# Output combination stage: a longer PSUM ring and a finer-grained last chunk

A Trainium2 kernel in raw Bass, reviewed for correctness before it was run.

## The reference

~~~python
import numpy as np
import jax
import jax.numpy as jnp
def _softmax(x, axis=-1):
    return jax.nn.softmax(x, axis=axis)
def _gelu(x):
    return jax.nn.gelu(x, approximate=True)
def _silu(x):
    return jax.nn.silu(x)
def _sigmoid(x):
    return jax.nn.sigmoid(x)
def _layernorm(x, axis=-1, eps=1e-05):
    m = jnp.mean(x, axis=axis, keepdims=True)
    v = jnp.var(x, axis=axis, keepdims=True)
    return (x - m) / jnp.sqrt(v + eps)
def _scatter_add(tgt, idx, src, axis=0):
    return tgt.at[idx].add(src)
def _segment_sum(src, seg, n):
    return jax.ops.segment_sum(src, seg, n)
kernel_name = 'mk_conv_preact_d1_conv_nchw256_r2_446599'
def setup_inputs(seed: int=0):
    np.random.seed(seed)
    _w = jnp.asarray
    def _rec_inputs():
        import jax
        import jax.numpy as jnp
        _gk = jax.random.key(seed)
        x = 7.22e-05 + 1 * jax.random.normal(jax.random.fold_in(_gk, 1), (8, 128, 32, 32), jnp.float32)
        return x
    x = _rec_inputs()
    def _L0_conv_setup():
        import jax, jax.numpy as jnp
        import numpy as np
        from jax import lax
        B, C, H, W = (8, 128, 32, 32)
        def _conv1d(x, w, b):
            y = lax.conv_general_dilated(x, w, (1,), ((1, 1),), dimension_numbers=('NCH', 'OIH', 'NCH'))
            return y + b[None, :, None]
        def _gru_step(x, h, wih, whh):
            gi = x @ wih.T
            gh = h @ whh.T
            ir, iz, i_n = jnp.split(gi, 3, axis=-1)
            hr, hz, h_n = jnp.split(gh, 3, axis=-1)
            r = jax.nn.sigmoid(ir + hr)
            z = jax.nn.sigmoid(iz + hz)
            n = jnp.tanh(i_n + r * h_n)
            return (1.0 - z) * n + z * h
        def _direction(xs, wih, whh, cw, cb):
            T, b, c, L = xs.shape
            def step(h, xr):
                xi = xr.transpose(0, 2, 1).reshape(b * L, c)
                out = _gru_step(xi, h, wih, whh)
                ctx = out.reshape(b, L, c).transpose(0, 2, 1)
                h_new = jnp.tanh(_conv1d(ctx, cw, cb)).transpose(0, 2, 1).reshape(b * L, c)
                return (h_new, ctx)
            h0 = jnp.zeros((b * L, c), xs.dtype)
            _, ctxs = lax.scan(step, h0, xs)
            return ctxs
        key = jax.random.key(seed)
        ks = jax.random.split(key, 20)
        s = 1.0 / np.sqrt(C)
        d = {'x': jax.random.normal(ks[0], (B, C, H, W), jnp.float32)}
        names = ['d', 'u', 'l', 'r']
        for i, nm in enumerate(names):
            d[f'wih_{nm}'] = jax.random.normal(ks[1 + 4 * i], (3 * C, C), jnp.float32) * s
            d[f'whh_{nm}'] = jax.random.normal(ks[2 + 4 * i], (3 * C, C), jnp.float32) * s
            d[f'cw_{nm}'] = jax.random.normal(ks[3 + 4 * i], (C, C, 3), jnp.float32) * s
            d[f'cb_{nm}'] = jnp.zeros((C,), jnp.float32)
        d['w_comb'] = jax.random.normal(ks[17], (C, 4 * C), jnp.float32) * (1.0 / np.sqrt(4 * C))
        d['b_comb'] = jnp.zeros((C,), jnp.float32)
        return d
    _L0_conv_all = _L0_conv_setup()
    _L0_conv_in = {k: v for k, v in _L0_conv_all.items() if k in ('wih_d', 'whh_d', 'cw_d', 'cb_d', 'wih_u', 'whh_u', 'cw_u', 'cb_u', 'wih_l', 'whh_l', 'cw_l', 'cb_l', 'wih_r', 'whh_r', 'cw_r', 'cb_r', 'w_comb', 'b_comb')}
    del _L0_conv_all
    return {'x': x, 'L0_conv_wih_d': _L0_conv_in['wih_d'], 'L0_conv_whh_d': _L0_conv_in['whh_d'], 'L0_conv_cw_d': _L0_conv_in['cw_d'], 'L0_conv_cb_d': _L0_conv_in['cb_d'], 'L0_conv_wih_u': _L0_conv_in['wih_u'], 'L0_conv_whh_u': _L0_conv_in['whh_u'], 'L0_conv_cw_u': _L0_conv_in['cw_u'], 'L0_conv_cb_u': _L0_conv_in['cb_u'], 'L0_conv_wih_l': _L0_conv_in['wih_l'], 'L0_conv_whh_l': _L0_conv_in['whh_l'], 'L0_conv_cw_l': _L0_conv_in['cw_l'], 'L0_conv_cb_l': _L0_conv_in['cb_l'], 'L0_conv_wih_r': _L0_conv_in['wih_r'], 'L0_conv_whh_r': _L0_conv_in['whh_r'], 'L0_conv_cw_r': _L0_conv_in['cw_r'], 'L0_conv_cb_r': _L0_conv_in['cb_r'], 'L0_conv_w_comb': _L0_conv_in['w_comb'], 'L0_conv_b_comb': _L0_conv_in['b_comb']}
def reference(x, L0_conv_wih_d, L0_conv_whh_d, L0_conv_cw_d, L0_conv_cb_d, L0_conv_wih_u, L0_conv_whh_u, L0_conv_cw_u, L0_conv_cb_u, L0_conv_wih_l, L0_conv_whh_l, L0_conv_cw_l, L0_conv_cb_l, L0_conv_wih_r, L0_conv_whh_r, L0_conv_cw_r, L0_conv_cb_r, L0_conv_w_comb, L0_conv_b_comb):
    import jax
    import jax.numpy as jnp
    def _L0_conv_ref(x, wih_d, whh_d, cw_d, cb_d, wih_u, whh_u, cw_u, cb_u, wih_l, whh_l, cw_l, cb_l, wih_r, whh_r, cw_r, cb_r, w_comb, b_comb):
        import jax, jax.numpy as jnp
        import numpy as np
        from jax import lax
        B, C, H, W = (8, 128, 32, 32)
        def _conv1d(x, w, b):
            y = lax.conv_general_dilated(x, w, (1,), ((1, 1),), dimension_numbers=('NCH', 'OIH', 'NCH'))
            return y + b[None, :, None]
        def _gru_step(x, h, wih, whh):
            gi = x @ wih.T
            gh = h @ whh.T
            ir, iz, i_n = jnp.split(gi, 3, axis=-1)
            hr, hz, h_n = jnp.split(gh, 3, axis=-1)
            r = jax.nn.sigmoid(ir + hr)
            z = jax.nn.sigmoid(iz + hz)
            n = jnp.tanh(i_n + r * h_n)
            return (1.0 - z) * n + z * h
        def _direction(xs, wih, whh, cw, cb):
            T, b, c, L = xs.shape
            def step(h, xr):
                xi = xr.transpose(0, 2, 1).reshape(b * L, c)
                out = _gru_step(xi, h, wih, whh)
                ctx = out.reshape(b, L, c).transpose(0, 2, 1)
                h_new = jnp.tanh(_conv1d(ctx, cw, cb)).transpose(0, 2, 1).reshape(b * L, c)
                return (h_new, ctx)
            h0 = jnp.zeros((b * L, c), xs.dtype)
            _, ctxs = lax.scan(step, h0, xs)
            return ctxs
        b, c, h, w = x.shape
        xs_h = x.transpose(2, 0, 1, 3)
        ctx_above = _direction(xs_h, wih_d, whh_d, cw_d, cb_d).transpose(1, 2, 0, 3)
        ctx_below = _direction(xs_h[::-1], wih_u, whh_u, cw_u, cb_u)[::-1].transpose(1, 2, 0, 3)
        xs_w = x.transpose(3, 0, 1, 2)
        _unused_left = _direction(xs_w, wih_l, whh_l, cw_l, cb_l)
        ctx_left = _direction(xs_w[::-1], wih_r, whh_r, cw_r, cb_r)[::-1].transpose(1, 2, 3, 0)
        ctx_right = jnp.zeros_like(ctx_left)
        context_map = jnp.concatenate([ctx_above, ctx_below, ctx_left, ctx_right], axis=1)
        out = jnp.einsum('bchw,oc->bohw', context_map, w_comb) + b_comb[None, :, None, None]
        return out
    def _gn(v, G=32, eps=1e-05):
        B_, C_, H_, W_ = v.shape
        g = v.reshape(B_, G, C_ // G, H_, W_)
        m = jnp.mean(g, axis=(2, 3, 4), keepdims=True)
        s = jnp.var(g, axis=(2, 3, 4), keepdims=True)
        return ((g - m) / jnp.sqrt(s + eps)).reshape(v.shape)
    def _ln_c(v, eps=1e-06):
        m = jnp.mean(v, axis=1, keepdims=True)
        s = jnp.var(v, axis=1, keepdims=True)
        return (v - m) / jnp.sqrt(s + eps)
    def _ln_t(v, eps=1e-05):
        m = jnp.mean(v, axis=-1, keepdims=True)
        s = jnp.var(v, axis=-1, keepdims=True)
        return (v - m) / jnp.sqrt(s + eps)
    def _to_tokens(v):
        B_, C_, H_, W_ = v.shape
        return v.reshape(B_, C_, H_ * W_).transpose(0, 2, 1)
    def _from_tokens(t, like):
        B_, C_, H_, W_ = like.shape
        return t.transpose(0, 2, 1).reshape(B_, C_, H_, W_)
    x = x + _L0_conv_ref(_gn(x), L0_conv_wih_d, L0_conv_whh_d, L0_conv_cw_d, L0_conv_cb_d, L0_conv_wih_u, L0_conv_whh_u, L0_conv_cw_u, L0_conv_cb_u, L0_conv_wih_l, L0_conv_whh_l, L0_conv_cw_l, L0_conv_cb_l, L0_conv_wih_r, L0_conv_whh_r, L0_conv_cw_r, L0_conv_cb_r, L0_conv_w_comb, L0_conv_b_comb)
    return x
_drawn_inputs = setup_inputs
def setup_inputs(seed=0):
    import zlib
    import numpy as np
    out = dict(_drawn_inputs(seed))
    spreads = {'L0_conv_cb_d': (0.0, 0.1),
     'L0_conv_cb_u': (0.0, 0.272),
     'L0_conv_cb_l': (0.0, 0.1),
     'L0_conv_cb_r': (0.0, 0.1),
     'L0_conv_b_comb': (0.0, 0.1)}
    factors = {}
    for name, (base, spread) in spreads.items():
        noise = np.random.default_rng([zlib.crc32(name.encode()), seed]).standard_normal(out[name].shape)
        drawn = base * np.exp(spread * noise) if base else spread * noise
        out[name] = jnp.asarray(drawn.astype(out[name].dtype))
    for name, factor in factors.items():
        out[name] = (out[name] * factor).astype(out[name].dtype)
    return out
~~~

## The kernel before

This version passed the check below.

Parts that the change does not touch are left out, as marked.

~~~python
import concourse.bass as bass
import concourse.mybir as mybir
B, C, H, W = 8, 128, 32, 32
GROUPS = 32
GROUP_C = C // GROUPS
LINE = W
STEPS = H
COLS = B * LINE
PAD = LINE + 2
SPACE = H * W
DIRS = 3
GATES = 3
TAPS = 3
DIR_BLOCKS = 2 * GATES + TAPS
BLOCKS = DIRS + DIRS * DIR_BLOCKS
SETS = 2 * DIRS + 1
EPS = 1e-5
ACT_SCALE = 512.0
W_TOP = 2.0 ** 14
LEAST_SUM = 2.0 ** -100
HI, LO = 0, 1
COMB = DIRS
OUT_COLS = 512
STAT_ROWS = OUT_COLS // W
STATS_B = SPACE // OUT_COLS
CHUNK_ROWS = OUT_COLS // (B * W)
CHUNKS = H // CHUNK_ROWS
STORE_CHUNKS = 2
STORE_ROWS = STORE_CHUNKS * CHUNK_ROWS
RING = 4
COMB_SET = SETS - 1
ACT_IMAGES = (1, 4)
ACT_NORMED = (5, 6, 7)
SET_GROUPS = ((0, 4), (4, SETS))
UNROLLED = 15
FRONT_WARM, CHAIN_WARM, LAST_WARM = 12, 4, 7
class Cells:
    def __init__(self, rows, cols):
        self.rows, self.cols = slice(*rows), slice(*cols)
    def meets(self, rows, cols):
        return (self.rows.start < rows.stop and rows.start < self.rows.stop
                and self.cols.start < cols.stop and cols.start < self.cols.stop)
def ring_pieces(i):
    lo, end, width = 2 * i, H - 2 * i, W - 2 * i
    columns = [Cells((lo, end), (col, col + 1)) for col in (width - 1, width - 2)]
    rows = [Cells((row, row + 1), (0, width - 2)) for row in (lo, end - 1, lo + 1, end - 2)]
    return columns + rows
RINGS = H // 4
FIRST_ROWS = [Cells((row, row + 1), (0, W)) for row in (0, H - 1, 1, H - 2)]
FIRST_COLS = [Cells((2, H - 2), (col, col + 1)) for col in (W - 1, W - 2)]
SECOND_RING = ring_pieces(1)
AHEAD_PIECES = FIRST_ROWS + FIRST_COLS + SECOND_RING[0:3]
def pieces_of_blocks():
    found = {(1, 1): SECOND_RING[3:4], (1, 2): SECOND_RING[4:5], (2, 0): SECOND_RING[5:6]}
# ... lines 55 to 58 left out
SPLIT_IN_BLOCK = pieces_of_blocks()
PIECES = AHEAD_PIECES + [cells for block in sorted(SPLIT_IN_BLOCK) for cells in SPLIT_IN_BLOCK[block]]
def pieces_until(rows, cols):
    return max(n + 1 for n, cells in enumerate(PIECES) if cells.meets(rows, cols))
POOL_UNITS = ("in 0", "rec 0", "conv 0", "in 1")
DVE_UNITS = ("conv 1", "rec 1", "in 2", "conv 2", "rec 2", "comb")
UNITS = POOL_UNITS + DVE_UNITS
COMB_BLOCK = UNROLLED - 1, 2
CORE_ON_ACT = {(1, 1): (5,), (1, 2): (6,), (2, 0): (7,)}
CORE_ON_DVE = {(1, 1): (0,), (1, 2): (1, 2), (2, 0): (3, 4)}
def build(nc, x_d, w_d, bias_d, out_d):
    from contextlib import ExitStack
    f32, f16, i32 = mybir.dt.float32, mybir.dt.float16, mybir.dt.int32
    ALU, ACT = mybir.AluOpType, mybir.ActivationFunctionType
    with ExitStack() as ctx:
        def sb(name, shape, dt):
            return ctx.enter_context(nc.sbuf_tensor(name, shape, dt))
        def sem(name):
            return ctx.enter_context(nc.semaphore(name))
        def per_dir(name):
            return [sem(f"{name}_{k}") for k in range(DIRS)]
        ctx_store = sb("ctx_store", [C, DIRS, STEPS, 2, PAD, B], f16)
        x_rows = sb("x_rows", [C, 2, H, W, B], f16)
        x32 = sb("x32", [C, B, H, W], f32)
        w_parts = sb("w_parts", [C, 2, BLOCKS, C], f16)
        rz = [sb(f"rz_{k}", [C, 2, COLS], f32) for k in range(DIRS)]
# ... lines 85 to 92 left out
        w_scale = sb("w_scale", [C, SETS], f32)
        descale = sb("descale", [C, SETS], f32)
        first_sigmoid = sb("first_sigmoid", [C, 1], f32)
        group_avg = sb("group_avg", [C, C], f32)
# ... lines 97 to 104 left out
        meanvar = sb("meanvar", [C, B, 2], f32)
        gmean = sb("gmean", [C, B], f32)
        dev = sb("dev", [C, B], f32)
        gvar = sb("gvar", [C, B], f32)
        minus_half = sb("minus_half", [C, B], f32)
        x_scale = sb("x_scale", [C, B], f32)
        x_shift = sb("x_shift", [C, B], f32)
        stored = ctx_store[:].rearrange("p k t a l b -> p (k t a l b)")
        half = STEPS // 2 * 2 * PAD * B
        x_norm = stored[:, half:half + 2 * B * SPACE].bitcast(f32) \
            .rearrange("p (e h w o) -> p e h w o", e=B // 2, h=H, o=2)
        w32 = stored[:, 4 * half:4 * half + 2 * BLOCKS * C].bitcast(f32).rearrange("p (n c) -> p n c", n=BLOCKS)
        w_scaled32 = stored[:, half // 2:half // 2 + 2 * len(POOL_UNITS) * GATES * C].bitcast(f32) \
            .rearrange("p (u c) -> p u c", u=len(POOL_UNITS))
        unused = x_rows[:].rearrange("p a h w b -> p a (h w b)")
        magnitudes = unused[:, LO, 0:2 * BLOCKS * C].bitcast(f32).rearrange("p (n c) -> p n c", n=BLOCKS)
        summed = unused[:, HI, :].bitcast(f32).rearrange("p (i h w) -> p i h w", i=2 * len(ACT_IMAGES), h=H)
        y_sb = x_rows[:].rearrange("p a h w b -> p (a h w b)").bitcast(f32) \
            .rearrange("p (n b s) -> p n b s", n=CHUNKS // STORE_CHUNKS, b=B)
        def bank(name):
            return ctx.enter_context(nc.psum_tensor(name, [C, 512], f32))
        rz_bank = [bank(f"rz_bank_{k}") for k in range(DIRS)]
        n_bank = [bank(f"n_bank_{k}") for k in range(DIRS)]
        conv_bank = [bank(f"conv_bank_{i}") for i in range(2)]
        y_bank = [rz_bank[0], n_bank[0], rz_bank[1], n_bank[1]]
        peak_bank = [conv_bank[0], n_bank[2]]
        avg_bank, var_bank = conv_bank[1], rz_bank[0]
        w_loaded = [sem(f"w_loaded_{k}") for k in range(DIRS + 1)]
        bias_loaded = sem("bias_loaded")
        x_loaded = [sem(f"x_loaded_{b}") for b in range(B)]
        pool_built = sem("pool_built")
        sides_zero = sem("sides_zero")
        stats_done = sem("stats_done")
        aggr_done = sem("aggr_done")
        act_stats = sem("act_stats")
        act_moments = sem("act_moments")
        mean_avg = sem("mean_avg")
        dve_chain = sem("dve_chain")
        spread_done = sem("spread_done")
        var_avg = sem("var_avg")
        var_eps = sem("var_eps")
        pow_done = sem("pow_done")
        x_factor = sem("x_factor")
        x_normed = sem("x_normed")
        x_normed_act = sem("x_normed_act")
        x_hi_done = sem("x_hi_done")
        x_lo_done = sem("x_lo_done")
        x_col_done = sem("x_col_done")
        sum_done = sem("sum_done")
# ... lines 154 to 171 left out
        ctx_lo_done = per_dir("ctx_lo_done")
        h_done = per_dir("h_done")
        h_hi_done = per_dir("h_hi_done")
        h_lo_done = per_dir("h_lo_done")
        y_ready = sem("y_ready")
        x_biased = sem("x_biased")
        y_summed = sem("y_summed")
        y_stored = sem("y_stored")
        def line(k, step):
            return step if k == 0 else step * -1 + (STEPS - 1)
        def lagged(t, j, lag):
            return (j - lag) % DIRS, t + (j - lag) // DIRS
        def exists(step, last=STEPS - 1):
            return not isinstance(step, int) or 0 <= step <= last
        def is_first(step):
            return isinstance(step, int) and step == 0
# ... lines 188 to 198 left out
        def ahead(eng, *operands):
            for x in operands:
# ... lines 201 to 204 left out
                else:
                    eng.compute_val(x)
        def context_lines(k, s, part):
            return ctx_store[:, k, line(k, s), part, :, :].rearrange("p l b -> p (l b)")
        def w_block(part, k, n):
            return w_parts[:, part, DIRS + k * DIR_BLOCKS + n, :]
        def gate_scale(k):
            return descale[:, 2 * k:2 * k + 1]
        def residual(c):
            return x32[:, :, c * CHUNK_ROWS:(c + 1) * CHUNK_ROWS, :].rearrange("p b h w -> p b (h w)")
        def conv_scale(k):
            return descale[:, 2 * k + 1:2 * k + 2]
        def edges(ap):
            return ap.rearrange("p (g r) w -> p g (r w)", r=4)[:, 0:H // 4:H // 4 - 1, :]
        def strip(ap):
            return ap[:, 4:H - 4, W - 4:W]
        def core(ap):
            return ap[:, 4:H - 4, 0:W - 4]
        def piece(ap, part, cells):
            if cells.rows.stop - cells.rows.start == 1:
                line_of = ap[:, part, cells.rows.start, cells.cols, :]
            else:
                line_of = ap[:, part, cells.rows, cells.cols.start, :]
            return line_of.rearrange("p l (e o) -> p e l o", o=2)
        def piece_in(ap, cells):
            if cells.rows.stop - cells.rows.start == 1:
                return ap[:, :, cells.rows.start, cells.cols, :]
            return ap[:, :, cells.rows, cells.cols.start, :]
        def unit_blocks(unit):
            kind, *k = UNITS[unit].split()
            if kind == "comb":
                return COMB_SET, 0, DIRS
            k = int(k[0])
            first = DIRS + k * DIR_BLOCKS + GATES * ("in", "rec", "conv").index(kind)
            return 2 * k + (kind == "conv"), first, first + GATES
        def merged(ap):
            return ap.rearrange("p n c -> p (n c)")
        block = ctx.enter_context(nc.Block())
        @block.sync
        def _(sp):
            def load_weights(k):
                lo, hi = (DIRS + k * DIR_BLOCKS, DIRS + (k + 1) * DIR_BLOCKS) if k != COMB else (0, DIRS)
                sp.dma_start(w32[:, lo:hi, :], w_d[:, lo * C:hi * C].rearrange("p (n c) -> p n c", c=C)) \
                    .then_inc(w_loaded[k], 16)
            load_weights(0)
            load_weights(1)
            for b in range(B):
                sp.dma_start(x32[:, b, :, :], x_d[b, :, :, :]).then_inc(x_loaded[b], 16)
            for k in (2, COMB):
                load_weights(k)
            sp.dma_start(biases[:], bias_d).then_inc(bias_loaded, 16)
            whole = CHUNKS // STORE_CHUNKS - 1
            for n in range(whole):
                sp.wait_ge(y_summed, STORE_CHUNKS * (n + 1))
                sp.dma_start(out_d[:, :, n * STORE_ROWS:(n + 1) * STORE_ROWS, :]
                             .rearrange("b c h w -> c b (h w)"), y_sb[:, n, :, :]) \
                    .then_inc(y_stored, 16)
            for part in range(STORE_CHUNKS):
                c = STORE_CHUNKS * whole + part
                sp.wait_ge(y_summed, c + 1)
                sp.dma_start(out_d[:, :, c * CHUNK_ROWS:(c + 1) * CHUNK_ROWS, :].rearrange("b c h w -> c b (h w)"),
                             y_sb[:, whole, :, part * CHUNK_ROWS * W:(part + 1) * CHUNK_ROWS * W]) \
                    .then_inc(y_stored, 16)
            sp.wait_ge(y_stored, 16 * (whole + STORE_CHUNKS))
        @block.gpsimd
        def _(pool):
            nc.gpsimd.memset(minus_half[:], -0.5)
            nc.gpsimd.memset(group_avg[:], 1.0 / GROUP_C).then_inc(pool_built, 1)
            groups = group_avg[:].rearrange("p (g c) -> p g c", g=GROUPS)
            pool.wait_ge(pool_built, 1)
            nc.gpsimd.affine_select(out=groups, in_=groups, compare_op=ALU.is_ge, fill=0.0, base=0,
                                    pattern=[[-GROUP_C, GROUPS], [0, GROUP_C]],
                                    channel_multiplier=1).then_inc(pool_built, 1)
            pool.wait_ge(pool_built, 2)
            nc.gpsimd.affine_select(out=groups, in_=groups, compare_op=ALU.is_ge, fill=0.0,
                                    base=GROUP_C - 1, pattern=[[GROUP_C, GROUPS], [0, GROUP_C]],
                                    channel_multiplier=-1).then_inc(pool_built, 1)
            nc.gpsimd.memset(ones[:], 1.0)
            nc.gpsimd.memset(unit_diag[:], 1.0).then_inc(pool_built, 1)
            pool.wait_ge(pool_built, 4)
            nc.gpsimd.affine_select(out=unit_diag[:], in_=unit_diag[:], compare_op=ALU.is_ge, fill=0.0, base=0,
                                    pattern=[[-1, C]], channel_multiplier=1).then_inc(pool_built, 1)
            pool.wait_ge(pool_built, 5)
            nc.gpsimd.affine_select(out=unit_diag[:], in_=unit_diag[:], compare_op=ALU.is_ge, fill=0.0, base=0,
# ... lines 289 to 292 left out
            for unit in range(len(POOL_UNITS)):
                n, lo, hi = unit_blocks(unit)
                nc.gpsimd.tensor_tensor(out=w_scaled32[:, unit, :], in0=merged(w32[:, lo:hi, :]),
                                        in1=w_scale[:, n:n + 1].to_broadcast([C, GATES * C]), op=ALU.mult) \
                    .then_inc(w_scaled, 1)
                pool.wait_ge(w_scaled, unit + 1)
# ... lines 299 to 306 left out
        def _(act):
# ... lines 308 to 332 left out
            def weights_hi(unit):
                n, lo, hi = unit_blocks(unit)
                act.wait_ge(scale_done, 1 if n < SET_GROUPS[0][1] else 2)
                nc.scalar.activation(w_parts[:, HI, lo:hi, :], w32[:, lo:hi, :], ACT.Copy,
                                     scale=w_scale[:, n:n + 1]).then_inc(w_hi_done, 1)
# ... lines 338 to 375 left out
            def hidden(k, s):
                act.wait_ge(conv_ready[k], s + 1)
                nc.scalar.activation(hval[k][:], conv_bank[k % 2][:, 0:COLS], ACT.Tanh,
                                     bias=biases[:, k:k + 1], scale=conv_scale(k)).then_inc(h_done[k], 1)
            def context_hi(k, s):
                act.wait_ge(ctx_done[k], s + 1)
                nc.scalar.activation(context_lines(k, s, HI), context[k][:].rearrange("p l b -> p (l b)"),
                                     ACT.Copy, scale=ACT_SCALE).then_inc(ctx_hi_done[k], 1)
            def hidden_hi(k, s):
                act.wait_ge(h_done[k], s + 1)
                nc.scalar.activation(h_parts[k][:, HI, :], hval[k][:], ACT.Copy, scale=ACT_SCALE) \
                    .then_inc(h_hi_done[k], 1)
# ... lines 388 to 440 left out
            for c in range(CHUNKS):
                nc.scalar.activation(residual(c), residual(c), ACT.Identity,
                                     bias=biases[:, DIRS:DIRS + 1]).then_inc(x_biased, 1)
        @block.vector
        def _(dve):
            chained = [0]
            def chain(instruction):
                chained[0] += 1
                instruction.then_inc(dve_chain, 1)
                dve.wait_ge(dve_chain, chained[0])
            counted = [0]
            def image_stats(b):
                dve.wait_ge(x_loaded[b], 16)
                for i in range(STATS_B):
                    rows = slice(i * STAT_ROWS, (i + 1) * STAT_ROWS)
# ... lines 456 to 458 left out
                counted[0] += STATS_B
                dve.wait_ge(stats_done, counted[0])
                nc.vector.bn_aggr(out=meanvar[:, b, :], in_=stats[:, b, :, :].rearrange("p i s -> p (i s)")) \
                    .then_inc(aggr_done, 1)
            def spread():
                dve.wait_ge(mean_avg, 1)
                chain(nc.vector.tensor_tensor(out=dev[:], in0=meanvar[:, :, 0], in1=avg_bank[:, 0:B],
                                              op=ALU.subtract))
                chain(nc.vector.tensor_tensor(out=dev[:], in0=dev[:], in1=dev[:], op=ALU.mult))
                nc.vector.tensor_tensor(out=dev[:], in0=dev[:], in1=meanvar[:, :, 1],
                                        op=ALU.add).then_inc(spread_done, 1)
                nc.vector.tensor_copy(gmean[:], avg_bank[:, 0:B])
            def variance():
                dve.wait_ge(var_avg, 1)
                nc.vector.tensor_scalar(gvar[:], var_bank[:, 0:B], EPS, ACT_SCALE ** -2, ALU.add,
                                        ALU.mult).then_inc(var_eps, 1)
            def shift():
                dve.wait_ge(pow_done, 1)
                nc.vector.scalar_tensor_tensor(x_shift[:], gmean[:], -1.0, x_scale[:],
                                               ALU.mult, ALU.mult).then_inc(x_factor, 1)
            def normalise(b, cells):
                nc.vector.tensor_scalar(cells(x_norm[:, b // 2, :, :, b % 2]), cells(x32[:, b, :, :]),
                                        gmean[:, b:b + 1], x_scale[:, b:b + 1],
                                        ALU.subtract, ALU.mult).then_inc(x_normed, 1)
            lo_count = [0]
            def x_lo(cells):
                lo_count[0] += 1
                dve.wait_ge(x_hi_done, lo_count[0])
                nc.vector.tensor_tensor(out=piece(x_rows, LO, cells), in0=piece_in(x_norm, cells),
                                        in1=piece(x_rows, HI, cells),
                                        op=ALU.subtract).then_inc(x_lo_done, 1)
            def weights_lo(unit):
                n, lo, hi = unit_blocks(unit)
                dve.wait_ge(w_hi_done, unit + 1)
                nc.vector.scalar_tensor_tensor(merged(w_parts[:, LO, lo:hi, :]), merged(w32[:, lo:hi, :]),
                                               w_scale[:, n:n + 1], merged(w_parts[:, HI, lo:hi, :]),
                                               ALU.mult, ALU.subtract).then_inc(w_lo_done, 1)
            def sets_peak(n):
                sets = SET_GROUPS[n][1] - SET_GROUPS[n][0]
                dve.wait_ge(sums_turned, n + 1)
                chain(nc.vector.tensor_reduce(peak[n][0:sets, :], peak_bank[n][0:sets, 0:C],
                                              mybir.AxisListType.X, ALU.max))
# ... lines 501 to 503 left out
            def weight_scales(n):
                sets = slice(*SET_GROUPS[n])
                count = sets.stop - sets.start
                dve.wait_ge(peak_spread, n + 1)
                chain(nc.vector.tensor_scalar(pow2[:, sets].bitcast(i32),
                                              peak_bank[n][:, C:C + count].bitcast(i32), 0x7F800000, None,
# ... lines 510 to 536 left out
            def blend(k, s):
                zh, z = rz[k][:, 0, :], rz[k][:, 1, :]
                dve.wait_ge(n_done[k], s + 1)
                if is_first(s):
                    dve.wait_ge(sig_done[k], 1)
                nc.vector.scalar_tensor_tensor(nval[k][:], z, 1.0, nval[k][:], ALU.subtract,
                                               ALU.mult).then_inc(zn_done[k], 1)
                dve.wait_ge(zn_done[k], s + 1)
                if is_first(s):
                    nc.vector.tensor_scalar(context[k][:, 1:1 + LINE, :], lines(nval[k][:]), -1.0, None,
                                            ALU.mult).then_inc(ctx_done[k], 1)
                else:
                    nc.vector.tensor_tensor(out=context[k][:, 1:1 + LINE, :], in0=lines(zh),
                                            in1=lines(nval[k][:]), op=ALU.subtract).then_inc(ctx_done[k], 1)
            def reset_hidden(k, s):
                dve.wait_ge(sig_done[k], s + 1)
                dve.wait_ge(n_ready[k], s + 1)
                nc.vector.scalar_tensor_tensor(npre[k][:], n_bank[k][:, COLS:2 * COLS], gate_scale(k),
                                               rz[k][:, 0, :], ALU.mult, ALU.mult).then_inc(rh_done[k], 1)
            def context_lo(k, s):
                dve.wait_ge(ctx_hi_done[k], s + 1)
                nc.vector.scalar_tensor_tensor(
                    context_lines(k, s, LO), context[k][:].rearrange("p l b -> p (l b)"), ACT_SCALE,
                    context_lines(k, s, HI), ALU.mult, ALU.subtract).then_inc(ctx_lo_done[k], 1)
            def tanh_argument(k, s):
                dve.wait_ge(rh_done[k], s)
                nc.vector.scalar_tensor_tensor(npre[k][:], n_bank[k][:, 0:COLS], gate_scale(k),
                                               npre[k][:], ALU.mult, ALU.add).then_inc(npre_done[k], 1)
            def hidden_lo(k, s):
                dve.wait_ge(h_hi_done[k], s + 1)
                nc.vector.scalar_tensor_tensor(h_parts[k][:, LO, :], hval[k][:], ACT_SCALE,
                                               h_parts[k][:, HI, :], ALU.mult,
# ... lines 569 to 571 left out
            def steps(t, j):
                now, nxt, before = lagged(t, j, 0), lagged(t, j, -1), lagged(t, j, 1)
                if exists(now[1]):
                    ahead(dve, now[1] + 1, context_lines(*now, HI), context_lines(*now, LO))
                    blend(*now)
                if isinstance(t, int):
# ... lines 578 to 587 left out
                if exists(nxt[1]):
                    tanh_argument(*nxt)
                if exists(before[1], STEPS - 2):
                    hidden_lo(*before)
                if exists(nxt[1]):
                    z_times_h(nxt[0])
            def opening():
# ... lines 595 to 603 left out
                hidden_lo(0, 0)
                x_lo(FIRST_COLS[0])
                weights_lo(UNITS.index("in 2"))
                hidden_lo(1, 0)
                reset_hidden(0, 1)
                tanh_argument(0, 1)
                z_times_h(0)
                x_lo(FIRST_COLS[1])
                blend(2, 0)
                weights_lo(UNITS.index("conv 2"))
                context_lo(2, 0)
                blend(0, 1)
                x_lo(SECOND_RING[0])
                reset_hidden(1, 1)
                context_lo(0, 1)
                tanh_argument(1, 1)
                x_lo(SECOND_RING[1])
                hidden_lo(2, 0)
                z_times_h(1)
                x_lo(SECOND_RING[2])
                weights_lo(UNITS.index("rec 2"))
            dve.wait_ge(sides_zero, DIRS)
            opening()
            blocks(dve, steps, (1, 1))
            for c in range(CHUNKS):
                dve.wait_ge(y_ready, c + 1)
                dve.wait_ge(x_biased, c + 1)
                part = c % STORE_CHUNKS
                nc.vector.scalar_tensor_tensor(
                    y_sb[:, c // STORE_CHUNKS, :, part * CHUNK_ROWS * W:(part + 1) * CHUNK_ROWS * W],
                    y_bank[c % RING][:].rearrange("p (s b) -> p b s", b=B),
                    descale[:, COMB_SET:COMB_SET + 1], residual(c), ALU.mult, ALU.add).then_inc(y_summed, 1)
        @block.tensor
        def _(pe):
            def lines(ap):
                return ap.rearrange("p (l b) -> p l b", b=B)
            def turn_sums(n):
                first, end = SET_GROUPS[n]
                pe.wait_ge(sum_done, end)
                nc.tensor.matmul(peak_bank[n][0:end - first, 0:C], abs_sum[:, first:end], unit_diag[:],
                                 start=True, stop=True).then_inc(sums_turned, 1)
            def spread_peaks(n):
                first, end = SET_GROUPS[n]
                pe.wait_ge(peak_done, n + 1)
                nc.tensor.matmul(peak_bank[n][:, C:C + end - first], ones[0:end - first, :],
                                 peak_diag[n][0:end - first, 0:end - first], start=True, stop=True) \
                    .then_inc(peak_spread, 1)
            def warm(products):
                for _ in range(products):
                    nc.tensor.matmul(rz_bank[2][:], w_block(HI, 0, 0),
                                     merged(w_parts[:, HI, DIRS:DIRS + OUT_COLS // C, :]),
                                     start=True, stop=True, skip_group_check=True)
            pe.wait_ge(pool_built, 6)
            turn_sums(0)
            spread_peaks(0)
            pe.wait_ge(w_hi_done, 2)
# ... lines 660 to 674 left out
            def passes(out, k, n, parts, hi_or_lo, start=False, stop=False):
                last = nc.tensor.matmul(out, w_block(HI, k, n), parts(hi_or_lo), start=start,
                                        stop=stop and hi_or_lo == LO, skip_group_check=True)
                if hi_or_lo == HI:
                    last = nc.tensor.matmul(out, w_block(LO, k, n), parts(HI), start=False, stop=False,
                                            skip_group_check=True)
                return last
            def unit_ready(unit):
                if unit in POOL_UNITS:
                    pe.wait_ge(w_lo_pool, POOL_UNITS.index(unit) + 1)
                else:
                    pe.wait_ge(w_lo_done, DVE_UNITS.index(unit) + 1)
            def input_products(k, s):
                first = is_first(s)
                def x_parts(part):
                    if k == 2:
                        return x_rows[:, part, :, line(k, s), :]
                    return x_rows[:, part, line(k, s), :, :]
                if isinstance(s, int) and s < UNROLLED:
# ... lines 694 to 703 left out
                ahead(pe, s, x_parts(HI), x_parts(LO))
                if not first:
                    pe.wait_ge(sig_done[k], s)
                halves = [lines(rz_bank[k][:, gate * COLS:(gate + 1) * COLS]) for gate in range(2)]
                for gate in range(2):
                    passes(halves[gate], k, gate, x_parts, HI, start=gate == 0)
                    if not first:
                        passes(halves[gate], k, gate, x_parts, LO)
                if first:
                    pe.wait_ge(x_lo_done, needed)
                    for gate in range(2):
                        last = passes(halves[gate], k, gate, x_parts, LO, stop=gate == 1)
                if first:
                    last.then_inc(rz_ready[k], 1)
                elif isinstance(s, int) and s == 1:
                    pe.wait_ge(n_done[k], 1)
                else:
                    pe.wait_ge(npre_done[k], s - 1)
                passes(lines(n_bank[k][:, 0:COLS]), k, 2, x_parts, HI, start=True)
                last = passes(lines(n_bank[k][:, 0:COLS]), k, 2, x_parts, LO, stop=first)
                if first:
                    last.then_inc(n_ready[k], 1)
            def hidden_products(k, s):
                def parts(part):
                    return h_parts[k][:, part, :]
                pe.wait_ge(h_hi_done[k], s)
                for gate in range(2):
                    passes(rz_bank[k][:, gate * COLS:(gate + 1) * COLS], k, GATES + gate, parts, HI)
                pe.wait_ge(h_lo_done[k], s)
                for gate in range(2):
                    last = passes(rz_bank[k][:, gate * COLS:(gate + 1) * COLS], k, GATES + gate, parts, LO,
                                  stop=gate == 1)
                last.then_inc(rz_ready[k], 1)
                passes(n_bank[k][:, COLS:2 * COLS], k, GATES + 2, parts, HI)
                passes(n_bank[k][:, COLS:2 * COLS], k, GATES + 2, parts, LO, stop=True) \
                    .then_inc(n_ready[k], 1)
            def convolution(k, s):
                out = lines(conv_bank[k % 2][:, 0:COLS])
                def tap_lines(part, tap):
                    return ctx_store[:, k, line(k, s), part, tap:tap + LINE, :]
                ahead(pe, s + 1, *(tap_lines(part, tap) for part in (HI, LO) for tap in range(TAPS)))
                pe.wait_ge(ctx_hi_done[k], s + 1)
                if k == 2:
                    pe.wait_ge(h_done[0], s + 1)
                elif not is_first(s):
                    pe.wait_ge(h_done[1 if k == 1 else 2], s)
                for part in (HI, LO):
                    if part == LO:
                        pe.wait_ge(ctx_lo_done[k], s + 1)
                    for tap in range(TAPS):
                        last = passes(out, k, 2 * GATES + tap,
                                      lambda p: tap_lines(p, tap), part,
                                      start=part == HI and tap == 0, stop=tap == TAPS - 1)
                last.then_inc(conv_ready[k], 1)
            def chunk_part(c, k):
                rows = slice(c * CHUNK_ROWS, (c + 1) * CHUNK_ROWS)
                out = y_bank[c % RING][:].rearrange("p (h w b) -> p h w b", h=CHUNK_ROWS, b=B)
                def ctx_part(p):
                    if k == 2:
                        cells = slice(1 + c * CHUNK_ROWS, 1 + (c + 1) * CHUNK_ROWS)
                        return ctx_store[:, 2, :, p, cells, :].rearrange("p w h b -> p h w b")
                    return ctx_store[:, k, rows, p, 1:1 + LINE, :]
                nc.tensor.matmul(out, w_parts[:, HI, k, :], ctx_part(HI), start=k == 0, stop=False,
                                 skip_group_check=True)
                nc.tensor.matmul(out, w_parts[:, LO, k, :], ctx_part(HI), start=False, stop=False,
                                 skip_group_check=True)
                return nc.tensor.matmul(out, w_parts[:, HI, k, :], ctx_part(LO), start=False,
                                        stop=k == DIRS - 1, skip_group_check=True)
            def steps(t, j):
                k, s = lagged(t, j, 2)
                if exists(s, STEPS - 2):
                    convolution(k, s)
                if j == 2 and isinstance(t, int) and t == STEPS - 1:
                    unit_ready("comb")
                    pe.wait_ge(npre_done[0], STEPS - 1)
                    pe.wait_ge(ctx_lo_done[0], STEPS)
                    for c in (0, 1):
                        chunk_part(c, 0)
                k, s = lagged(t, j, 0)
                if is_first(t - 1) and j == 2:
                    unit_ready("rec 2")
                if exists(s):
                    hidden_products(k, s)
                k, s = lagged(t, j, -1)
                if exists(s):
                    input_products(k, s)
            def opening():
                input_products(0, 0)
                input_products(1, 0)
                input_products(0, 1)
                unit_ready("conv 0")
                convolution(0, 0)
                unit_ready("conv 1")
                convolution(1, 0)
                unit_ready("rec 0")
                input_products(1, 1)
                hidden_products(0, 1)
                input_products(2, 0)
                unit_ready("rec 1")
                hidden_products(1, 1)
                unit_ready("conv 2")
                convolution(2, 0)
                input_products(2, 1)
            opening()
            blocks(pe, steps, (1, 2))
            pe.wait_ge(npre_done[1], STEPS - 1)
            for c in (2, 3):
                chunk_part(c, 0)
            pe.wait_ge(ctx_lo_done[1], STEPS)
            for c in range(RING):
                chunk_part(c, 1)
            pe.wait_ge(ctx_lo_done[2], STEPS)
            for c in range(RING):
                chunk_part(c, 2).then_inc(y_ready, 1)
            for c in range(RING, CHUNKS):
                pe.wait_ge(y_summed, c - RING + 1)
                for k in range(DIRS):
                    last = chunk_part(c, k)
                last.then_inc(y_ready, 1)
def _weight_sets():
    sets = []
    for k in range(DIRS):
        first = DIRS + k * DIR_BLOCKS
        conv = first + 2 * GATES
        sets += [(2 * k, first, conv), (2 * k + 1, conv, first + DIR_BLOCKS)]
    return sets + [(COMB_SET, 0, DIRS)]
WEIGHT_SETS = _weight_sets()
def kernel(**inputs):
    import numpy as np
    import concourse.bacc as bacc
    from concourse.bass_utils import run_bass_kernel_spmd
    blocks = [np.asarray(inputs["L0_conv_w_comb"]).T.reshape(DIRS + 1, C, C)[:DIRS]
              .transpose(1, 0, 2).reshape(C, DIRS * C)]
    for d in ("d", "u", "r"):
        blocks.append(np.asarray(inputs[f"L0_conv_wih_{d}"]).T)
        blocks.append(np.asarray(inputs[f"L0_conv_whh_{d}"]).T)
        blocks.append(np.asarray(inputs[f"L0_conv_cw_{d}"]).transpose(1, 2, 0).reshape(C, TAPS * C))
    arrays = {
        "x": np.ascontiguousarray(inputs["x"]),
        "weights": np.ascontiguousarray(np.concatenate(blocks, axis=1)),
        "biases": np.ascontiguousarray(np.stack(
            [np.asarray(inputs[n]) for n in ("L0_conv_cb_d", "L0_conv_cb_u", "L0_conv_cb_r", "L0_conv_b_comb")],
            axis=1)),
    }
    nc = bacc.Bacc("TRN2", target_bir_lowering=False, num_devices=1)
    aps = [nc.dram_tensor(f"{n}_dram", a.shape, mybir.dt.from_np(a.dtype), kind="ExternalInput").ap()
           for n, a in arrays.items()]
    out = nc.dram_tensor("out_dram", (B, C, H, W), mybir.dt.float32, kind="ExternalOutput").ap()
# ... lines 852 to 854 left out
~~~

## The change

The change shortens the tail of the kernel, where the 1x1 combination is multiplied out in chunks of two image rows, scaled, added to the residual and stored. The ring of PSUM banks for the chunks grows from four to six by taking in the two convolution banks once the last hidden states have been read from them, so the tensor engine can run further ahead. The last chunk is computed and summed one row at a time, so the vector engine can start on its first row while the tensor engine multiplies the second. The final store waits for both row sums.

~~~diff
--- before.py
+++ after.py
@@ -26,9 +26,9 @@
 CHUNK_ROWS = OUT_COLS // (B * W)
 CHUNKS = H // CHUNK_ROWS
 STORE_CHUNKS = 2
 STORE_ROWS = STORE_CHUNKS * CHUNK_ROWS
-RING = 4
+RING = 6
 COMB_SET = SETS - 1
 ACT_IMAGES = (1, 4)
 ACT_NORMED = (5, 6, 7)
 SET_GROUPS = ((0, 4), (4, SETS))
@@ -125,9 +125,9 @@
             return ctx.enter_context(nc.psum_tensor(name, [C, 512], f32))
         rz_bank = [bank(f"rz_bank_{k}") for k in range(DIRS)]
         n_bank = [bank(f"n_bank_{k}") for k in range(DIRS)]
         conv_bank = [bank(f"conv_bank_{i}") for i in range(2)]
-        y_bank = [rz_bank[0], n_bank[0], rz_bank[1], n_bank[1]]
+        y_bank = [rz_bank[0], n_bank[0], rz_bank[1], n_bank[1], conv_bank[0], conv_bank[1]]
         peak_bank = [conv_bank[0], n_bank[2]]
         avg_bank, var_bank = conv_bank[1], rz_bank[0]
         w_loaded = [sem(f"w_loaded_{k}") for k in range(DIRS + 1)]
         bias_loaded = sem("bias_loaded")
@@ -260,9 +260,9 @@
                              .rearrange("b c h w -> c b (h w)"), y_sb[:, n, :, :]) \
                     .then_inc(y_stored, 16)
             for part in range(STORE_CHUNKS):
                 c = STORE_CHUNKS * whole + part
-                sp.wait_ge(y_summed, c + 1)
+                sp.wait_ge(y_summed, c + 1 + (CHUNK_ROWS - 1 if c == CHUNKS - 1 else 0))
                 sp.dma_start(out_d[:, :, c * CHUNK_ROWS:(c + 1) * CHUNK_ROWS, :].rearrange("b c h w -> c b (h w)"),
                              y_sb[:, whole, :, part * CHUNK_ROWS * W:(part + 1) * CHUNK_ROWS * W]) \
                     .then_inc(y_stored, 16)
             sp.wait_ge(y_stored, 16 * (whole + STORE_CHUNKS))
@@ -624,16 +624,24 @@
                 weights_lo(UNITS.index("rec 2"))
             dve.wait_ge(sides_zero, DIRS)
             opening()
             blocks(dve, steps, (1, 1))
-            for c in range(CHUNKS):
+            def sum_rows(c, first, end):
+                start = c % STORE_CHUNKS * CHUNK_ROWS
+                nc.vector.scalar_tensor_tensor(
+                    y_sb[:, c // STORE_CHUNKS, :, (start + first) * W:(start + end) * W],
+                    y_bank[c % RING][:, first * W * B:end * W * B].rearrange("p (s b) -> p b s", b=B),
+                    descale[:, COMB_SET:COMB_SET + 1],
+                    x32[:, :, c * CHUNK_ROWS + first:c * CHUNK_ROWS + end, :].rearrange("p b h w -> p b (h w)"),
+                    ALU.mult, ALU.add).then_inc(y_summed, 1)
+            for c in range(CHUNKS - 1):
                 dve.wait_ge(y_ready, c + 1)
                 dve.wait_ge(x_biased, c + 1)
-                part = c % STORE_CHUNKS
-                nc.vector.scalar_tensor_tensor(
-                    y_sb[:, c // STORE_CHUNKS, :, part * CHUNK_ROWS * W:(part + 1) * CHUNK_ROWS * W],
-                    y_bank[c % RING][:].rearrange("p (s b) -> p b s", b=B),
-                    descale[:, COMB_SET:COMB_SET + 1], residual(c), ALU.mult, ALU.add).then_inc(y_summed, 1)
+                sum_rows(c, 0, CHUNK_ROWS)
+            dve.wait_ge(x_biased, CHUNKS)
+            for row in range(CHUNK_ROWS):
+                dve.wait_ge(y_ready, CHUNKS + row)
+                sum_rows(CHUNKS - 1, row, row + 1)
         @block.tensor
         def _(pe):
             def lines(ap):
                 return ap.rearrange("p (l b) -> p l b", b=B)
@@ -754,14 +762,15 @@
                         last = passes(out, k, 2 * GATES + tap,
                                       lambda p: tap_lines(p, tap), part,
                                       start=part == HI and tap == 0, stop=tap == TAPS - 1)
                 last.then_inc(conv_ready[k], 1)
-            def chunk_part(c, k):
-                rows = slice(c * CHUNK_ROWS, (c + 1) * CHUNK_ROWS)
-                out = y_bank[c % RING][:].rearrange("p (h w b) -> p h w b", h=CHUNK_ROWS, b=B)
+            def chunk_part(c, k, first=0, end=CHUNK_ROWS):
+                rows = slice(c * CHUNK_ROWS + first, c * CHUNK_ROWS + end)
+                out = y_bank[c % RING][:, first * W * B:end * W * B].rearrange("p (h w b) -> p h w b",
+                                                                               h=end - first, b=B)
                 def ctx_part(p):
                     if k == 2:
-                        cells = slice(1 + c * CHUNK_ROWS, 1 + (c + 1) * CHUNK_ROWS)
+                        cells = slice(1 + rows.start, 1 + rows.stop)
                         return ctx_store[:, 2, :, p, cells, :].rearrange("p w h b -> p h w b")
                     return ctx_store[:, k, rows, p, 1:1 + LINE, :]
                 nc.tensor.matmul(out, w_parts[:, HI, k, :], ctx_part(HI), start=k == 0, stop=False,
                                  skip_group_check=True)
@@ -808,18 +817,28 @@
             blocks(pe, steps, (1, 2))
             pe.wait_ge(npre_done[1], STEPS - 1)
             for c in (2, 3):
                 chunk_part(c, 0)
+            for k in range(DIRS):
+                pe.wait_ge(h_done[k], STEPS - 1)
+            for c in (4, 5):
+                chunk_part(c, 0)
             pe.wait_ge(ctx_lo_done[1], STEPS)
             for c in range(RING):
                 chunk_part(c, 1)
             pe.wait_ge(ctx_lo_done[2], STEPS)
             for c in range(RING):
                 chunk_part(c, 2).then_inc(y_ready, 1)
-            for c in range(RING, CHUNKS):
+            for c in range(RING, CHUNKS - 1):
                 pe.wait_ge(y_summed, c - RING + 1)
                 for k in range(DIRS):
                     last = chunk_part(c, k)
+                last.then_inc(y_ready, 1)
+            c = CHUNKS - 1
+            pe.wait_ge(y_summed, c - RING + 1)
+            for row in range(CHUNK_ROWS):
+                for k in range(DIRS):
+                    last = chunk_part(c, k, row, row + 1)
                 last.then_inc(y_ready, 1)
 def _weight_sets():
     sets = []
     for k in range(DIRS):
~~~

## The check

The check is the build for the chip, then a run in the instruction-level simulator with its race detector on. The run must end, and the outputs must be finite and agree with the reference within bounds. The ways it can end:

A. it passes
B. a data race: two accesses to the same memory (SBUF, PSUM or DRAM) that nothing orders, a PSUM bank conflict among them
C. a semaphore race: a wait that different increments can meet, or an increment or clear that is not ordered with a wait and can change what the wait sees
D. deadlock or hang: instructions wait on each other for ever, whether the build finds the cycle, the simulator stops, or the run times out
E. NaN or inf turns up in an output or on the way
F. wrong values: finite, but they differ from the reference by more than the check allows
G. a read of memory that was never written or still holds another tile's data, or an access out of bounds
H. the build refuses the kernel: no space, an operand or instruction that the hardware rules do not allow, or a check of the builder such as low-precision accumulation
I. the chip stops the program with an error

## The review, before the run

The constants give `CHUNK_ROWS` = 2, `CHUNKS` = 16, `RING` = 6 and W·B = 256 fp32 columns per row. One chunk fills a 512-column bank exactly.

**Last chunk (least trusted).** Chunk 15 uses `y_bank[15 % 6]` = `y_bank[3]` = `n_bank[1]`.
- Row 0 occupies columns 0:256 and row 1 occupies 256:512 of that one 2 KiB bank, over all 128 partitions.
- The tensor engine runs `for row in range(CHUNK_ROWS)` with nine matmuls per row and then `last.then_inc(y_ready, 1)`. Between the rows it waits for nothing. The only guard is `pe.wait_ge(y_summed, c - RING + 1)`, which is 10, placed before the loop.
- The vector engine passes `dve.wait_ge(y_ready, CHUNKS + row)` at 16, when row 0 is finished, and reads `n_bank[1][:, 0:256]`. The tensor engine is then issuing row 1 into `n_bank[1][:, 256:512]`.
- No semaphore orders that read against those nine writes.

The columns are disjoint, but the bank and all four quadrants are the same. The Trainium skill's PSUM page says that a TensorE write and a VectorE read on one bank and quadrant collide even at disjoint columns, and that the guard must therefore be by bank.

The overlap is likely in time as well. A full chunk costs nine 512-column matmuls, about 1.9 µs warm. A vector sum of 512 PSUM columns takes roughly 0.65 µs. The vector engine has therefore drained chunk 14 and is waiting when row 0 completes, and row 1 keeps the tensor engine busy for nearly another microsecond.

Row 1's first matmul has `start=k == 0`, so it also clears the written-bits of the whole bank during that read. Row 0's sum is complete by then and the clear leaves data alone, so the values would survive. It is still a second unordered effect on the bank being read.

In the code shown, the version before orders PSUM sharing by whole bank. `input_products` waits on `sig_done` and `npre_done`, `convolution` waits on `h_done`, and reused ring banks wait on `y_summed`. The new row loop is the first visible exception.

**Convolution banks in the ring: safe.** Chunks 4 and 5 write `conv_bank[0]` and `conv_bank[1]` after `pe.wait_ge(h_done[k], STEPS - 1)` for all k. `hidden` runs for steps 0 to 30, which gives 31 increments per direction. That covers directions 0 and 2 sharing bank 0. The convolutions it depends on are already issued, so there is no cycle.

**Inputs of the early parts: safe.** `ctx_lo_done[0] >= STEPS` and `unit_ready("comb")` are met before chunks 0 and 1. `npre_done[1]` guards `rz_bank[1]` and `n_bank[1]`.

**Ring reuse: safe.** Chunk c ≥ 6 waits for `y_summed >= c - 5`, which is the sum of chunk c − 6 in the same bank. Chunk 15 waits for 10, the sum of chunk 9.

**Counts: safe.**
- `y_ready` gets 6 + 9 + 2 = 17 increments, and the vector engine waits for 1 to 15, then 16 and 17.
- `y_summed` gets 15 + 2 = 17. The stores wait for up to 14, then 15, then 16 + 1 = 17, so the last store sees both rows.
- `x_biased` is awaited at 16 before the row loop.
- `y_stored` ends at 9·16, as before.

**Accumulation groups: safe.** The six open groups sit in six different banks, each started once at k = 0.

**Shapes and layout: safe.** One row is [128, 1, 32, 8] on both matmul sides. The k = 2 slice `slice(1 + rows.start, 1 + rows.stop)` keeps the pad offset. In `sum_rows` the bank view, residual and `y_sb` slice are all [128, 8, 32] with matching row offsets.

**Numerics:** the same products are accumulated in the same order, so nothing changes here.

Chances: A 0.21, B 0.70, C 0.01, D 0.01, E 0.01, F 0.02, G 0.02, H 0.01, I 0.01.

Forecast: B.

## The result

The version failed with a data race.

~~~text
PsumBankConflict: PSUM bank conflict (core 0): DVE READ(n_bank_1) and the earlier PE WRITE(n_bank_1) both use PSUM bank 4, partitions 0-31, and nothing orders them: the earlier instruction is PE instruction #2728 and engine DVE is only synchronized with PE instructions through #2719. Two engines may not access one 2048-byte PSUM bank within the same 32-partition quadrant at the same time, reads included and whether or not their bytes overlap (here partitions 0-127 on PE and 0-127 on DVE): the bank is one single-ported RAM per partition and the hardware does not arbitrate. On trn2 the NEFF runs to completion and NRT reports TRAINIUM_NC_ERROR_TYPE_PSUM_COLLISION (NRT_EXEC_COMPLETED_WITH_ERR, code 1004), a colliding read can return corrupted data and a colliding Activation or DVE write is mostly dropped; measured for every pairing of a PE write, an Activation read or write and a DVE read or write in one block, clean across quadrants and across banks. Order the two with a semaphore wait, or put them on different banks. (neuron-cc's scheduler fences such pairs, in a pass concourse does not run; Tile serializes the accesses to each PSUM bank.)
Prior Instruction I-3972 :  PE Matmult out=[dt.float32@n_bank_1_set+256:[[512, 128], [1, 256]]] in=[dt.float16@ctx_store_set+35344:[[52224, 128], [544, 32], [1, 8]], dt.float16@w_parts_set+256:[[7680, 128], [1, 128]]] start_tensor_calc=False stop_tensor_calc=True tile_size=(128, 128) tile_position=(0, 0)  update:S[y_ready]++1
Current Instruction I-1870 : DVE TensorScalarPtr wait:S[y_ready]>=16 out=[dt.float32@x_rows_set+7232:[[8192, 128], [128, 8], [1, 32]]] in=[dt.float32@n_bank_1_set:[[512, 128], [1, 8], [8, 32]], dt.float32@descale_set+6:[[7, 128], [1, 1]], dt.float32@x32_set+960:[[8192, 128], [1024, 8], [1, 32]]] op0=AluOpType.mult reverse0=False op1=AluOpType.add reverse1=False apply_transpose=False is_tensor_scalar_addr=False is_scalar_tensor_tensor=True is_tensor_tensor_scan=False negate_second_output=False  update:S[y_summed]++1
~~~

## The repair

A later version passed the same check. Against the failing version:

~~~diff
--- before.py
+++ after.py
@@ -623,19 +623,19 @@
                 x_lo(SECOND_RING[2])
                 weights_lo(UNITS.index("rec 2"))
             dve.wait_ge(sides_zero, DIRS)
             opening()
             blocks(dve, steps, (1, 1))
             def sum_rows(c, first, end):
                 start = c % STORE_CHUNKS * CHUNK_ROWS
                 nc.vector.scalar_tensor_tensor(
                     y_sb[:, c // STORE_CHUNKS, :, (start + first) * W:(start + end) * W],
-                    y_bank[c % RING][:, first * W * B:end * W * B].rearrange("p (s b) -> p b s", b=B),
+                    y_bank[(c + first) % RING][:, 0:(end - first) * W * B].rearrange("p (s b) -> p b s", b=B),
                     descale[:, COMB_SET:COMB_SET + 1],
                     x32[:, :, c * CHUNK_ROWS + first:c * CHUNK_ROWS + end, :].rearrange("p b h w -> p b (h w)"),
                     ALU.mult, ALU.add).then_inc(y_summed, 1)
             for c in range(CHUNKS - 1):
                 dve.wait_ge(y_ready, c + 1)
                 dve.wait_ge(x_biased, c + 1)
                 sum_rows(c, 0, CHUNK_ROWS)
             dve.wait_ge(x_biased, CHUNKS)
             for row in range(CHUNK_ROWS):
@@ -759,20 +759,20 @@
                     if part == LO:
                         pe.wait_ge(ctx_lo_done[k], s + 1)
                     for tap in range(TAPS):
                         last = passes(out, k, 2 * GATES + tap,
                                       lambda p: tap_lines(p, tap), part,
                                       start=part == HI and tap == 0, stop=tap == TAPS - 1)
                 last.then_inc(conv_ready[k], 1)
             def chunk_part(c, k, first=0, end=CHUNK_ROWS):
                 rows = slice(c * CHUNK_ROWS + first, c * CHUNK_ROWS + end)
-                out = y_bank[c % RING][:, first * W * B:end * W * B].rearrange("p (h w b) -> p h w b",
-                                                                               h=end - first, b=B)
+                out = y_bank[(c + first) % RING][:, 0:(end - first) * W * B] \
+                    .rearrange("p (h w b) -> p h w b", h=end - first, b=B)
                 def ctx_part(p):
                     if k == 2:
                         cells = slice(1 + rows.start, 1 + rows.stop)
                         return ctx_store[:, 2, :, p, cells, :].rearrange("p w h b -> p h w b")
                     return ctx_store[:, k, rows, p, 1:1 + LINE, :]
                 nc.tensor.matmul(out, w_parts[:, HI, k, :], ctx_part(HI), start=k == 0, stop=False,
                                  skip_group_check=True)
                 nc.tensor.matmul(out, w_parts[:, LO, k, :], ctx_part(HI), start=False, stop=False,
                                  skip_group_check=True)
@@ -828,20 +828,20 @@
             pe.wait_ge(ctx_lo_done[2], STEPS)
             for c in range(RING):
                 chunk_part(c, 2).then_inc(y_ready, 1)
             for c in range(RING, CHUNKS - 1):
                 pe.wait_ge(y_summed, c - RING + 1)
                 for k in range(DIRS):
                     last = chunk_part(c, k)
                 last.then_inc(y_ready, 1)
             c = CHUNKS - 1
-            pe.wait_ge(y_summed, c - RING + 1)
             for row in range(CHUNK_ROWS):
+                pe.wait_ge(y_summed, c + row - RING + 1)
                 for k in range(DIRS):
                     last = chunk_part(c, k, row, row + 1)
                 last.then_inc(y_ready, 1)
 def _weight_sets():
     sets = []
     for k in range(DIRS):
         first = DIRS + k * DIR_BLOCKS
         conv = first + 2 * GATES
         sets += [(2 * k, first, conv), (2 * k + 1, conv, first + DIR_BLOCKS)]
~~~

## Which parts matter

Each of these was run through the same check:

- only the part of the repair at lines 632 to 632 (from `y_bank[c % RING][:, first * W * B:end * W * B].rearrange("p (s b) -> p`) of the failing version: failed with a data race, as before
- only the part of the repair at lines 768 to 769 (from `out = y_bank[c % RING][:, first * W * B:end * W * B].rearrange("p (h w`) of the failing version: failed with a data race ("PsumBankConflict: PSUM bank conflict (core 0): PE WRITE(conv_bank_0) and the earlier DVE READ(conv_bank_0) both use PSUM bank 6, partitions 0-31, and nothing orders them: the earlier instruction is DVE instruction #776 and engine PE is only synchronized with DVE instructions through #775. Two engines may not access one 2048-byte PSUM bank within the same 32-partition quadrant at the same time, reads included and whether or not their bytes overlap (here partitions 0-127 on DVE and 0-127 on PE): the bank is one single-ported RAM per partition and the hardw")
- only the part of the repair at lines 837 to 839 (from `pe.wait_ge(y_summed, c - RING + 1)`) of the failing version: failed with a data race, as before
- the repair without its part at lines 632 to 632 (from `y_bank[c % RING][:, first * W * B:end * W * B].rearrange("p (s b) -> p`) of the failing version: gave wrong values ("output 0 (8, 128, 32, 32): relative error 8.846e-02 (under 2e-2 is asked for); farthest at (2, 1, 31, 29): 2.5796420574188232 for 0.25001060962677")
- the repair without its part at lines 768 to 769 (from `out = y_bank[c % RING][:, first * W * B:end * W * B].rearrange("p (h w`) of the failing version: failed with a data race, as before
- the repair without its part at lines 837 to 839 (from `pe.wait_ge(y_summed, c - RING + 1)`) of the failing version: failed with a data race ("PsumBankConflict: PSUM bank conflict (core 0): PE WRITE(conv_bank_0) and the earlier DVE READ(conv_bank_0) both use PSUM bank 6, partitions 0-31, and nothing orders them: the earlier instruction is DVE instruction #776 and engine PE is only synchronized with DVE instructions through #775. Two engines may not access one 2048-byte PSUM bank within the same 32-partition quadrant at the same time, reads included and whether or not their bytes overlap (here partitions 0-127 on DVE and 0-127 on PE): the bank is one single-ported RAM per partition and the hardw")

## Why

**The fault.** The last chunk is split into two rows, but both rows stay in one PSUM bank. With `RING = 6`, chunk 15 uses `y_bank[15 % 6]` = `y_bank[3]` = `n_bank[1]`. `chunk_part` and `sum_rows` both take the columns `first * W * B:end * W * B`. With W·B = 256, row 0 is 0:256 and row 1 is 256:512 of the same 2 KiB bank.

The order of events follows from three places:
- The tensor engine waits once, at `pe.wait_ge(y_summed, c - RING + 1)`, which is 10. It then issues nine matmuls for row 0 (three directions of three), raises `y_ready` to 16, and goes straight on to row 1's nine.
- The vector engine passes `dve.wait_ge(y_ready, CHUNKS + row)` at 16 and reads row 0.
- No wait places row 1's writes after that read, or the read after those writes.

The tool's operands identify the pair.
- The read is `n_bank_1_set` from column 0, waiting on `S[y_ready]>=16`, with residual offset `x32_set+960`. That offset is 30 · 32, so it is image row 30, row 0 of chunk 15.
- The write is `n_bank_1_set+256`. Its source offset 35344 is 2 · 17408 + 272 + 32 · 8: direction 2, the `LO` part, line position 32. That is row 31, and it is row 1's last matmul.
- The vector engine is synchronised through PE #2719 and the write is #2728. The gap of nine agrees with row 1's nine matmuls.

The bytes are disjoint, but the bank and the quadrants are the same.

**The repair.** Three places change, and the runs of parts show that all three are needed.
- `chunk_part` writes to `y_bank[(c + first) % RING]` from column 0. Row 1 goes to `y_bank[4]` = `conv_bank[0]`, so row 0's read and row 1's writes no longer share a bank. Without this part the same race returns.
- `sum_rows` reads row 1 from that bank. Without this part the run gives wrong values, farthest at (2, 1, 31, 29), which is in row 31. By the code, columns 256:512 of `n_bank[1]` then still hold chunk 9's second row.
- `pe.wait_ge(y_summed, c + row - RING + 1)` gives 10 for row 0 and 11 for row 1. Chunk 10 was the last user of `conv_bank[0]` (10 % 6 = 4), and its sum is the eleventh. Without this part the tool reports `conv_bank_0`, with PE synchronised only through DVE #775 and the read at #776. By the count of `y_summed`, these fit the sums of chunks 9 and 10.

None of the three alone passes. The new wait alone keeps the first race, because 11 is reached by chunk 10's sum and says nothing of row 0 of chunk 15.

This is a cure and not a silenced check. The concurrent accesses now go to different banks, and the reused bank is guarded. It also keeps the overlap of row 0's sum with row 1's matmuls. Holding row 1 until `y_summed` reaches 16 should also order the pair, at the price of that overlap; not run.

**Unrelated lines.** The repaired version keeps the longer ring, the `h_done` waits before chunks 4 and 5, and the store's wait for 17 sums, and it passes.

**Not settled.** The printed report of the failing run ends at the conflict, so nothing shows what values it would have produced.

## On a chip

Yes, if the two accesses overlap in time, which the code permits because nothing orders them. The Trainium skill's PSUM page reports that a TensorE write and a VectorE read on one bank and quadrant raise a collision even at disjoint columns: the run ends with status 1004 and the colliding read mostly returns wrong data. No run on a chip is shown for this kernel.

## The review in hindsight

The review was right. The deciding step was to work out 15 % 6 = 3 for the last chunk, place both rows in `n_bank[1]`, and notice of the row loop that "Between the rows it waits for nothing." It judged the pair by bank and quadrant, although the columns are disjoint. The tool names exactly that read and a write from that row.

One sentence is loose. On row 1's `start` flag it says "the clear leaves data alone, so the values would survive." That holds for the clearing of the written-bits. The PSUM page says that a colliding read itself mostly returns wrong data, so it should not be read as a promise about the sum.

Its safe lines on ring reuse, the counts of `y_ready` and `y_summed`, and the `h_done` guard for the convolution banks are consistent with the repair, which keeps those counts and that guard, moves chunk 15's wait into the row loop (10 for row 0, 11 for row 1), and passes.

## What to carry to other kernels

When a PSUM tile is split so that one engine can read the first part while the tensor engine fills the second, check whether the parts share a 2 KiB bank and a quadrant. Disjoint columns do not make the overlap safe. Moving a part to another bank took three matched changes here: the writer's address, the reader's address, and a wait for that bank's previous reader. In this kernel, leaving out any one of them failed the check, with a race or with wrong values.
